# A change to a kernel

A Trainium2 kernel in raw Bass. Each change is traced through the code before it is run; then its result is given, and at the end why.

## The inputs

From the reference program:

~~~python
kernel_name = 'mk_seq_postln_d1_jaxref_r8_1f2560'
_drawn_inputs = setup_inputs
def setup_inputs(seed: int=0):
    np.random.seed(seed)
    _w = jnp.asarray
    def _L0_attn_setup():
        import jax, jax.numpy as jnp
        import numpy as np
        import math
        NUM_HEADS = 16
        key = jax.random.key(seed)
        ks = jax.random.split(key, 5)
        B, S, D = (2, 256, 256)
        scale = 1.0 / math.sqrt(D)
        return {'x': jax.random.normal(ks[0], (B, S, D), dtype=jnp.float32), 'Wq': jax.random.normal(ks[1], (D, D), dtype=jnp.float32) * scale, 'Wk': jax.random.normal(ks[2], (D, D), dtype=jnp.float32) * scale, 'Wv': jax.random.normal(ks[3], (D, D), dtype=jnp.float32) * scale, 'Wp': jax.random.normal(ks[4], (D, D), dtype=jnp.float32) * scale}
    _L0_attn_in = _L0_attn_setup()
    def _L0_ffn_setup():
        import jax, jax.numpy as jnp
        import numpy as np
        H, I, E, K = (256, 96, 8, 2)
        NUM_LOADED = 8
        key = jax.random.key(seed)
        ks = jax.random.split(key, 5)
        scale = 0.02
        return {'hidden_states': jax.random.normal(ks[0], (2, 128, H), dtype=jnp.float32), 'router_w': jax.random.normal(ks[1], (E, H), dtype=jnp.float32) * scale, 'gate_w': jax.random.normal(ks[2], (E, I, H), dtype=jnp.float32) * scale, 'up_w': jax.random.normal(ks[3], (E, I, H), dtype=jnp.float32) * scale, 'down_w': jax.random.normal(ks[4], (E, H, I), dtype=jnp.float32) * scale}
    _L0_ffn_in = _L0_ffn_setup()
    _d = {'L0_attn_x': _L0_attn_in['x'], 'L0_attn_Wq': _L0_attn_in['Wq'], 'L0_attn_Wk': _L0_attn_in['Wk'], 'L0_attn_Wv': _L0_attn_in['Wv'], 'L0_attn_Wp': _L0_attn_in['Wp'], 'L0_ffn_router_w': _L0_ffn_in['router_w'], 'L0_ffn_gate_w': _L0_ffn_in['gate_w'], 'L0_ffn_up_w': _L0_ffn_in['up_w'], 'L0_ffn_down_w': _L0_ffn_in['down_w']}
    _x0 = _d['L0_attn_x']
    _d['L0_attn_x'] = jax.random.normal(jax.random.fold_in(jax.random.key(seed), 1), (2, 512, 256), dtype=_x0.dtype)
    del _x0
    return _d
def setup_inputs(seed=0):
    import zlib
    import numpy as np
    out = dict(_drawn_inputs(seed))
    spreads = {}
    factors = {'L0_ffn_router_w': 8.0,
     'L0_ffn_gate_w': 7.777,
     'L0_ffn_up_w': 7.713,
     'L0_ffn_down_w': 7.692}
    for name, (base, spread) in spreads.items():
        noise = np.random.default_rng([zlib.crc32(name.encode()), seed]).standard_normal(out[name].shape)
        drawn = base * np.exp(spread * noise) if base else spread * noise
        out[name] = jnp.asarray(drawn.astype(out[name].dtype))
    for name, factor in factors.items():
        out[name] = (out[name] * factor).astype(out[name].dtype)
    return out
~~~

## The kernel

This version passes the check below. Parts that the changes do not touch are left out, as marked.

~~~python
from contextlib import ExitStack
import concourse.bass as bass
from concourse import mybir
F32 = mybir.dt.float32
F32R = mybir.dt.float32r
BF16 = mybir.dt.bfloat16
U32 = mybir.dt.uint32
ALU = mybir.AluOpType
ACT = mybir.ActivationFunctionType
AX = mybir.AxisListType
P = 128
B, S, D = 2, 512, 256
H, HD = 16, 16
KC = D // P
NT = S // P
QH = 4
NQ = H // QH
G = B * NQ
E, I = 8, 96
EI = E * I
FC = EI // P
EPS = 1e-5
SCALE = HD ** -0.5
MASKED = -1e30
STACK = 4 * HD
MAXROW = 96
SLOTS = 3
SEG = [0, 512, 896, 1152]
PTW = 1280
VW = 32
UNITS1 = [(3, [h]) for h in range(4)] + [(2, [h]) for h in range(4)] + [(1, [0, 1]), (1, [2, 3]), (0, [0, 1, 2, 3])]
UNITS2 = [(3 - t, hs) for t, hs in UNITS1]
NU = len(UNITS1)
CONSTS = 7 + 2 * SLOTS
CONSTS_ALL = CONSTS + E + 7
MASK_AFTER = [4, 8, 10, 11]
def make_plan():
    plan = [("PROJ", 0, n) for n in range(4)] + [("V", 0, n) for n in range(4)]
    first = [("S1", 0, u) for u in range(NU)] + [("NM", 0, 0)]
    rest = [("PROJ", 1, n) for n in range(4)] + [("V", 1, n) for n in range(4)]
    while rest or first:
        plan += first[:2]
        plan += rest[:1]
        first, rest = first[2:], rest[1:]
    for i in range(G + 1):
        extra = []
        if i == NQ + 1:
            extra = [("OTR", 0, 0), ("OTR", 0, 1), ("Y", 0, 0), ("Y", 0, 1), ("LN1", 0, 0), ("XT", 0, 0), ("XT", 0, 1),
                     ("RL", 0, 0), ("RT", 0, 0), ("RC", 0, 0)]
        for u in range(NU):
            if i + 1 < G:
                plan.append(("S1", i + 1, u))
            if i >= 1 and u in (0, 2, 4, 6):
                plan.append(("PV", i - 1, u // 2))
            if i < G and u % 2:
                plan.append(("S2", i, u // 2))
            if extra and u >= 1:
                plan.append(extra.pop(0))
        if i >= 1:
            plan.append(("OC", i - 1, 0))
        if i + 1 < G:
            plan.append(("NM", i + 1, 0))
        if i < G:
            for u in range(5, NU):
                plan.append(("S2", i, u))
                if u == 7 and i >= 1:
                    plan.append(("OT", i - 1, 0))
        else:
            plan.append(("OT", i - 1, 0))
    late = [("OTR", 1, 0), ("OTR", 1, 1), ("Y", 1, 0), ("Y", 1, 1), ("LN1", 1, 0), ("XT", 1, 0), ("XT", 1, 1),
            ("RL", 1, 0), ("RT", 1, 0), ("RC", 1, 0)]
    for b in range(B):
        for c in range(FC):
            plan.append(("GU", b, c))
            if b == 0:
                plan += late[:2]
                late = late[2:]
            if c >= 1:
                plan.append(("DN", b, c - 1))
        plan.append(("DN", b, FC - 1))
        plan.append(("LN2", b, 0))
    return plan
PLAN = make_plan()
MISC = {s: n for n, s in enumerate([s for s in PLAN if s[0] in ("OT", "OTR", "Y", "XT", "RL", "RT", "RC")])}
PROJ_BANK = {s: n for n, s in enumerate([s for s in PLAN if s[0] in ("PROJ", "V")])}
def layer_kernel(nc, xT_d, x_d, wqkv_d, wp_d, wr_d, wgu_d, wd_d, out_d):
    with ExitStack() as ctx:
        def sb(name, shape, dt=F32):
            return ctx.enter_context(nc.sbuf_tensor(name, shape, dt))
        def sem(name):
            return ctx.enter_context(nc.semaphore(name))
        early = sb("early", [P, 14 * 256])
        xT = early[:, 0:KC * B * S].rearrange("p (k n) -> p k n", k=KC)
        wqkv = early[:, KC * B * S:].rearrange("p (w k n) -> p w k n", w=3, k=KC)
        gu_raw = early[:, 0:KC * 2 * EI].rearrange("p (k n) -> p k n", k=KC)
        wp = sb("wp", [P, KC, D])
        wd_raw = sb("wd_raw", [P, FC, D])
        wr_raw = sb("wr_raw", [P, KC, E])
# ... lines 99 to 101 left out
        gu_hi = qk[0][:, 0:3].rearrange("p a k n -> p (a k n)").rearrange("p (k n) -> p k n", k=KC)
        gu_lo = qk[1][:, 0:3].rearrange("p a k n -> p (a k n)").rearrange("p (k n) -> p k n", k=KC)
        vv = sb("vv", [P, B * NT, H, VW])
        stacks = sb("stacks", [P, SLOTS, 2, QH, S], F32R)
        flat = [stacks[:, n].rearrange("p a h n -> p (a h n)") for n in range(SLOTS)]
        h_hl = flat[0][:, 0:3 * 2 * S].rearrange("p (r a n) -> p r a n", r=3, a=2)
        wd_hl = flat[2][:, 0:2 * FC * D].rearrange("p (a c n) -> p a c n", a=2, c=FC)
        pt = sb("pt", [P, 2, QH, PTW])
        temps = pt[:, 0].rearrange("p h n -> p (h n)")
        silu_g = temps[:, 0:2 * S].rearrange("p (r n) -> p r n", r=2)
        gated = temps[:, 2 * S:4 * S].rearrange("p (r n) -> p r n", r=2)
        hidden = temps[:, 4 * S:6 * S].rearrange("p (r n) -> p r n", r=2)
        ot = sb("ot", [P, 2, S])
# ... lines 115 to 138 left out
        identb = sb("identb", [P, P], BF16)
        maskb = sb("maskb", [P, P], BF16)
        spread = attnT[0:2 * E].rearrange("p k n -> p (k n)")[:, 0:EI]
        spread_r = sb("spread_r", [2 * E, EI], F32R)
        iota_e = sb("iota_e", [P, E])
        eps = sb("eps", [P, 1])
        bank = [ctx.enter_context(nc.psum_tensor(f"bank{n}", [P, 512], F32)) for n in range(8)]
        s1_bank, s2_bank, pv_bank, nm_bank, misc = bank[0:2], bank[2:4], bank[4:6], bank[6], bank[7]
        proj_bank = bank[2:6]
        up_bank, gate_bank, coef_bank, y_bank = bank[0:2], bank[2:4], bank[4], bank[5:7]
        ld_xT = [sem(f"ld_xT{b}") for b in range(B)]
        ld_wqkv, ld_wp, ld_x, ld_wr, ld_gu, ld_wd = (sem(n) for n in ("ld_wqkv", "ld_wp", "ld_x", "ld_wr", "ld_gu", "ld_wd"))
        consts = sem("consts")
        pool_own = sem("pool_own")
        proj = sem("proj")
        qk_hi = sem("qk_hi")
        qk_lo = sem("qk_lo")
        v_done = sem("v_done")
        filled = [sem(f"filled{n}") for n in range(SLOTS)]
        s1 = sem("s1")
        s1_read = sem("s1_read")
        nm_t = sem("nm_t")
        nm_hi = sem("nm_hi_done")
        nm_lo = sem("nm_lo_done")
        nm_in = sem("nm_in")
        s2 = sem("s2")
        exp_done = sem("exp_done")
        masked = sem("masked")
        pv = sem("pv")
        ot_copied = sem("ot_copied")
# ... lines 169 to 180 left out
        th_done = sem("th_done")
        coef_done = sem("coef_done")
        coefT_done = sem("coefT_done")
        gu_split = sem("gu_split")
        wd_split = sem("wd_split")
        gate = sem("gate")
        up = sem("up")
        silu_done = sem("silu_done")
        gated_done = sem("gated_done")
        hid = sem("hid")
        hid_hi = sem("hid_hi")
# ... lines 192 to 195 left out
        block = ctx.enter_context(nc.Block())
        @block.sync
        def _(sp):
            for b in range(B):
                sp.dma_start(xT[:, :, b * S:(b + 1) * S], xT_d[:, :, b * S:(b + 1) * S]).then_inc(ld_xT[b], 16)
                if b == 0:
                    sp.dma_start(wqkv, wqkv_d).then_inc(ld_wqkv, 16)
            sp.dma_start(x[:, :, :], x_d).then_inc(ld_x, 16)
            sp.dma_start(wp[:, :, :], wp_d).then_inc(ld_wp, 16)
            sp.dma_start(wr_raw[:, :, :], wr_d).then_inc(ld_wr, 16)
            sp.dma_start(wd_raw[:, :, :], wd_d).then_inc(ld_wd, 16)
            def fill(g):
                b, c, r = g // NQ, g % NQ // 2, 64 * (g % 2)
                sp.wait_ge(qk_lo, 4 * b + 2 * c + 2)
                sp.wait_ge(qk_hi, 4 * b + 2 * c + 2)
                if g >= SLOTS:
                    sp.wait_ge(s2, NU * (g - SLOTS + 1))
                for side, parts in ((0, (0, 1, 0, 1)), (1, (2, 2, 3, 3))):
                    for n, part in enumerate(parts):
                        sp.dma_start(stacks[HD * n:HD * n + HD, g % SLOTS, side, :, :].bitcast(F32),
                                     qk[b][r:r + 64, part, c, :].bitcast(F32)).then_inc(filled[g % SLOTS], 16)
            for step, g, u in PLAN:
                if step == "S1" and u == 0 and g == 0:
                    fill(0)
                if step == "V" and g == 1 and u == 0:
                    fill(1)
                    fill(2)
                if step == "NM":
                    sp.wait_ge(nm_hi, g + 1)
                    sp.wait_ge(nm_lo, g + 1)
                    for n in range(2):
                        sp.dma_start(stacks[MAXROW + n:MAXROW + n + 1, g % SLOTS, 1, :, :].bitcast(F32),
                                     nm[n][:, :].bitcast(F32)).then_inc(nm_in, 16)
                    if g == 0:
                        sp.wait_ge(proj, len(PROJ_BANK))
                        sp.dma_start(gu_raw, wgu_d).then_inc(ld_gu, 16)
                    if g >= 1 and g + 2 < G:
                        fill(g + 2)
                if step == "LN2":
                    sp.wait_ge(ln_done, 2 + g + 1)
                    sp.dma_start(out_d[:, g * NT:(g + 1) * NT, :], x[:, g * NT:(g + 1) * NT, :]).then_inc(stored, 16)
            sp.wait_ge(stored, 16 * B)
        @block.gpsimd
        def _(pool):
            made = 0
            def make(ins):
                nonlocal made
                made += 1
                ins.then_inc(consts, 1)
                pool.wait_ge(consts, made)
# ... lines 246 to 266 left out
            make(nc.gpsimd.tensor_copy(spread_r[:, :], spread[:, :]))
            pool.wait_ge(ld_wr, 16)
            make(nc.gpsimd.tensor_copy(wr[:, :, 0:E], wr_raw[:, :, :]))
            make(nc.gpsimd.tensor_tensor(wr[:, :, E:2 * E], wr_raw[:, :, :], wr[:, :, 0:E].bitcast(F32), ALU.subtract))
            assert made == CONSTS_ALL
            own = 0
            def split(hi, lo, raw, done):
                nonlocal own
                nc.gpsimd.tensor_copy(hi, raw).then_inc(pool_own, 1)
                own += 1
                pool.wait_ge(pool_own, own)
                nc.gpsimd.tensor_tensor(lo, raw, hi.bitcast(F32), ALU.subtract).then_inc(done, 1)
            for step, g, u in PLAN:
                if step == "S2" and u + 1 in MASK_AFTER:
                    j = MASK_AFTER.index(u + 1)
                    pool.wait_ge(exp_done, NU * g + u + 1)
                    v = pt[:, g % 2, :, SEG[j]:SEG[j] + P]
                    nc.gpsimd.affine_select(out=v, in_=v, compare_op=ALU.is_ge, fill=0.0, base=0,
                                            pattern=[[0, QH], [1, P]], channel_multiplier=-1).then_inc(masked, 1)
                    if g == 6 and j == 0:
                        pool.wait_ge(ld_gu, 16)
                        for n in range(SLOTS):
                            pool.wait_ge(filled[n], 128 * ((G - 1 - n) // SLOTS + 1))
                    if (g == 6 and j < 3) or (g == 7 and j < 3):
                        n = 3 * (g - 6) + j
                        for k in range(KC):
                            cols = slice(n * 256, n * 256 + 256)
                            split(gu_hi[:, k, cols], gu_lo[:, k, cols], gu_raw[:, k, cols], gu_split)
                    if g in (6, 7) and j == 3:
                        if g == 6:
                            pool.wait_ge(ld_wd, 16)
                        for c in range(3 * (g - 6), 3 * (g - 6) + 3):
                            split(wd_hl[:, 0, c, :], wd_hl[:, 1, c, :], wd_raw[:, c, :], wd_split)
                if step == "GU":
                    n = FC * g + u
                    pool.wait_ge(hid_hi, n + 1)
                    if n >= 3:
                        pool.wait_ge(down, n - 2)
                    nc.gpsimd.tensor_tensor(h_hl[:, n % 3, 1, :], hidden[:, n % 2, :], h_hl[:, n % 3, 0, :].bitcast(F32),
                                            ALU.subtract).then_inc(hid_lo, 1)
        @block.scalar
        def _(act):
            for step, g, u in PLAN:
                if step == "PROJ":
                    act.wait_ge(proj, PROJ_BANK[step, g, u] + 1)
                    nc.scalar.copy(qk[g][:, 2 * (u % 2), u // 2, :], proj_bank[PROJ_BANK[step, g, u] % 4][:, :]).then_inc(qk_hi, 1)
                elif step == "V":
                    act.wait_ge(proj, PROJ_BANK[step, g, u] + 1)
                    nc.scalar.copy(vv[:, g * NT + u, :, 0:HD],
                                   proj_bank[PROJ_BANK[step, g, u] % 4][:, 0:D].rearrange("p (h d) -> p h d", h=H)).then_inc(v_done, 1)
                elif step == "NM":
                    act.wait_ge(nm_t, g + 1)
                    if g >= 1:
                        act.wait_ge(nm_in, 32 * g)
                    nc.scalar.mul(nm[0][:, :], nm_bank[0:QH, :], -1.0).then_inc(nm_hi, 1)
                elif step == "S2":
                    j, heads = UNITS2[u]
                    w = S - P * j
                    n = NU * g + u
                    act.wait_ge(s2, n + 1)
                    if g >= 2 and u == 0:
                        act.wait_ge(pv, NT * (g - 1))
                    nc.scalar.activation(pt[:, g % 2, heads[0]:heads[-1] + 1, SEG[j]:SEG[j] + w],
                                         s2_bank[n % 2][:, 0:w * len(heads)].rearrange("p (h n) -> p h n", h=len(heads)),
                                         ACT.Exp, scale=SCALE).then_inc(exp_done, 1)
                elif step == "OC":
                    act.wait_ge(pv, NT * (g + 1))
                    if g >= 2:
                        act.wait_ge(m_full, MISC["OT", g - 2, 0] + 1)
                    nc.scalar.copy(ot[:, g % 2, :], pv_bank[g % 2][:, :]).then_inc(ot_copied, 1)
                elif step == "OTR":
                    act.wait_ge(m_full, MISC[step, g, u] + 1)
                    if g == 0 and u == 0:
                        act.wait_ge(consts, CONSTS_ALL)
                    nc.scalar.copy(attnT[:, u, :], misc[:, :]).then_inc(m_read, 1)
                elif step == "LN1":
                    act.wait_ge(stat_done, NT * (g + 1))
                    act.wait_ge(consts, CONSTS_ALL)
                    nc.scalar.activation(std[:, NT * g:NT * g + NT], mv[:, NT * g:NT * g + NT, 1], ACT.Sqrt,
                                         bias=eps[:, :]).then_inc(std_done, 1)
# ... lines 347 to 356 left out
                elif step == "RT":
                    act.wait_ge(gap_done, g + 1)
                    nc.scalar.activation(th[:, :], gap[:, :], ACT.Tanh, scale=0.5).then_inc(th_done, 1)
                elif step == "GU":
                    n = FC * g + u
                    act.wait_ge(gate, n + 1)
                    if n == 0:
                        act.wait_ge(pv, NT * G)
                    if n >= 2:
                        act.wait_ge(gated_done, n - 1)
                    nc.scalar.activation(silu_g[:, n % 2, :], gate_bank[n % 2][:, :], ACT.Silu).then_inc(silu_done, 1)
                    act.wait_ge(hid, n + 1)
                    if n >= 3:
                        act.wait_ge(down, n - 2)
                    nc.scalar.copy(h_hl[:, n % 3, 0, :], hidden[:, n % 2, :]).then_inc(hid_hi, 1)
        @block.vector
        def _(dve):
            own = 0
            def then(ins):
                nonlocal own
                own += 1
                ins.then_inc(dve_own, 1)
                dve.wait_ge(dve_own, own)
            def norm_stats(n):
                then(nc.vector.bn_stats(stats[:, n, :], x[:, n % (B * NT), :]))
                nc.vector.bn_aggr(mv[:, n, :], stats[:, n, :]).then_inc(stat_done, 1)
            def norm_apply(first, count):
                dve.wait_ge(std_done, first // NT + 1)
                then(nc.vector.reciprocal(rstd[:, first:first + NT], std[:, first:first + NT]))
                for n in range(first, first + NT):
                    t = n % (B * NT)
                    last = nc.vector.tensor_scalar(x[:, t, :], x[:, t, :], mv[:, n, 0:1], rstd[:, n:n + 1],
                                                   ALU.subtract, ALU.mult)
                last.then_inc(ln_done, 1)
            for step, g, u in PLAN:
                if step == "PROJ":
                    n = PROJ_BANK[step, g, u]
                    side = 2 * (u % 2)
                    dve.wait_ge(qk_hi, 4 * g + u + 1)
                    nc.vector.tensor_tensor(qk[g][:, side + 1, u // 2, :], proj_bank[n % 4][:, :],
                                            qk[g][:, side, u // 2, :].bitcast(F32), ALU.subtract).then_inc(qk_lo, 1)
                elif step == "S1":
                    t, heads = UNITS1[u]
                    w = P * (t + 1)
                    n = NU * g + u
                    dve.wait_ge(s1, n + 1)
                    nc.vector.tensor_reduce(mx[:, g % 2, t, heads[0]:heads[-1] + 1],
                                            s1_bank[n % 2][:, 0:w * len(heads)].rearrange("p (h n) -> p h n", h=len(heads)),
                                            AX.X, ALU.max).then_inc(s1_read, 1)
                elif step == "NM":
                    dve.wait_ge(nm_hi, g + 1)
                    nc.vector.scalar_tensor_tensor(out=nm[1][:, :], in0=nm_bank[0:QH, :], scalar=-1.0,
                                                   in1=nm[0][:, :].bitcast(F32), op0=ALU.mult,
                                                   op1=ALU.subtract).then_inc(nm_lo, 1)
                elif step == "OT":
                    m = misc[:, :].rearrange("p (t h c) -> p t h c", t=NT, h=QH)
                    dve.wait_ge(m_full, MISC[step, g, u] + 1)
                    if g == NQ:
                        dve.wait_ge(m_full, MISC["OTR", 0, 1] + 1)
# ... lines 416 to 483 left out
                elif step == "RC":
                    dve.wait_ge(m_full, MISC[step, g, u] + 1)
                    nc.vector.tensor_copy(coefT[:, g, :], misc[0:2 * E, :]).then_inc(coefT_done, 1)
                    dve.wait_ge(coefT_done, g + 1)
                    dve.sem_inc(m_read, 1)
                elif step == "GU":
                    n = FC * g + u
                    dve.wait_ge(silu_done, n + 1)
                    dve.wait_ge(up, n + 1)
                    nc.vector.tensor_tensor(gated[:, n % 2, :], up_bank[n % 2][:, :], silu_g[:, n % 2, :],
                                            ALU.mult).then_inc(gated_done, 1)
                    dve.wait_ge(gated_done, n + 1)
                    if n >= 2:
                        dve.wait_ge(hid_lo, n - 1)
                    nc.vector.tensor_tensor(hidden[:, n % 2, :], coef_bank[:, :], gated[:, n % 2, :],
                                            ALU.mult).then_inc(hid, 1)
        @block.tensor
        def _(pe):
            def misc_free(step):
                if MISC[step] >= 1:
                    pe.wait_ge(m_read, MISC[step])
            for step, g, u in PLAN:
                if step in ("PROJ", "V"):
                    n = PROJ_BANK[step, g, u]
                    if n == 0:
                        pe.wait_ge(ld_wqkv, 16)
                    if n == 0 or step == "PROJ" and g == 1 and u == 0:
                        pe.wait_ge(ld_xT[g], 16)
                    before = [s for s, m in PROJ_BANK.items() if m == n - 4]
                    if before and before[0][0] == "PROJ":
                        pe.wait_ge(qk_lo, 4 * before[0][1] + before[0][2] + 1)
                    elif before:
                        pe.wait_ge(v_done, 4 * before[0][1] + before[0][2] + 1)
                    for k in range(KC):
                        if step == "PROJ":
# ... lines 519 to 525 left out
                elif step == "S1":
# ... lines 527 to 529 left out
                    if u == 0:
                        pe.wait_ge(filled[g % SLOTS], 128 * (g // SLOTS + 1))
                    if n == 0:
                        pe.wait_ge(consts, CONSTS)
                    if n >= 2:
                        pe.wait_ge(s1_read, n - 1)
                    for m, h in enumerate(heads):
                        nc.tensor.matmul(s1_bank[n % 2][:, m * w:m * w + w], stacks[0:MAXROW, g % SLOTS, 1, h, t * P:t * P + P],
                                         stacks[0:MAXROW, g % SLOTS, 0, h, 0:w], start=True, stop=False)
                        last = nc.tensor.matmul(s1_bank[n % 2][:, m * w + w - P:m * w + w], identb[:, :], maskb[:, :],
                                                start=False, stop=True)
                    last.then_inc(s1, 1)
                elif step == "NM":
                    pe.wait_ge(s1_read, NU * (g + 1))
                    if g >= 1:
                        pe.wait_ge(nm_lo, g)
                    for t in range(NT):
                        last = nc.tensor.transpose(nm_bank[0:QH, t * P:t * P + P], mx[:, g % 2, t, :], ident[:, :])
                    last.then_inc(nm_t, 1)
                elif step == "S2":
                    j, heads = UNITS2[u]
                    w = S - P * j
                    n = NU * g + u
                    if u == 0:
                        pe.wait_ge(nm_in, 32 * (g + 1))
                    if n == 0:
                        pe.wait_ge(qk_lo, 8)
                        pe.wait_ge(v_done, 8)
                    if n >= 2:
                        pe.wait_ge(exp_done, n - 1)
                    for m, h in enumerate(heads):
                        last = nc.tensor.matmul(s2_bank[n % 2][:, m * w:m * w + w],
# ... lines 562 to 564 left out
                elif step == "PV":
                    j = u
                    pe.wait_ge(masked, NT * g + j + 1)
                    if g >= 2 and j == 0:
                        pe.wait_ge(ot_copied, g - 1)
                    for h in range(QH):
                        last = nc.tensor.matmul(pv_bank[g % 2][32 * h:32 * h + VW, j * P:S],
                                                vv[:, g // NQ * NT + j, g % NQ * QH + h, :],
                                                pt[:, g % 2, h, SEG[j]:SEG[j] + S - P * j],
                                                start=(j == 0), stop=(j == NT - 1))
                    last.then_inc(pv, 1)
                elif step == "OT":
                    misc_free((step, g, u))
                    pe.wait_ge(ot_copied, g + 1)
                    for t in range(NT):
                        last = nc.tensor.transpose(misc[:, t * P:t * P + P], ot[:, g % 2, t * P:t * P + P], ident[:, :])
# ... lines 581 to 623 left out
                elif step == "GU":
                    n = FC * g + u
                    if n == 0:
                        pe.wait_ge(gu_split, KC * 6)
                        pe.wait_ge(exp_done, NU * G)
                        pe.wait_ge(s1_read, NU * G)
                        pe.wait_ge(ot_copied, G)
                        pe.wait_ge(nm_lo, G)
                    if u == 0:
                        pe.wait_ge(x1T_done, KC * (g + 1))
                    if n >= 2:
                        pe.wait_ge(silu_done, n - 1)
                        pe.wait_ge(gated_done, n - 1)
                    for dst, col in ((gate_bank[n % 2], u * P), (up_bank[n % 2], EI + u * P)):
                        for k in range(KC):
                            for w, part in ((gu_lo, 0), (gu_hi, 1), (gu_hi, 0)):
                                last = nc.tensor.matmul(dst[:, :], w[:, k, col:col + P], x1T[:, part, g, k, :],
                                                        start=(k == 0 and w is gu_lo), stop=(k == KC - 1 and w is gu_hi and part == 0))
                        if dst is gate_bank[n % 2]:
                            last.then_inc(gate, 1)
                    if u == 0:
                        pe.wait_ge(coefT_done, g + 1)
                    if n >= 1:
                        pe.wait_ge(hid, n)
                    nc.tensor.matmul(coef_bank[:, :], spread_r[:, u * P:u * P + P], coefT[:, g, :],
                                     start=True, stop=True).then_inc(up, 1)
                elif step == "DN":
                    n = FC * g + u
                    pe.wait_ge(hid_hi, n + 1)
                    pe.wait_ge(hid_lo, n + 1)
                    if n == 0:
                        pe.wait_ge(wd_split, FC)
                    if u == 0 and g >= 1:
                        pe.wait_ge(y_read, 2 * g)
                    for t in range(NT):
                        for part, w in ((1, 0), (0, 1), (0, 0)):
# ... lines 660 to 664 left out
def kernel(L0_attn_x, L0_attn_Wq, L0_attn_Wk, L0_attn_Wv, L0_attn_Wp, L0_ffn_router_w, L0_ffn_gate_w, L0_ffn_up_w, L0_ffn_down_w):
# ... lines 666 to 668 left out
    def rows(a):
        return np.ascontiguousarray(a.reshape(-1, P, a.shape[1]).transpose(1, 0, 2))
    def by_group(w):
        return w.T.reshape(D, NQ, QH, HD).transpose(0, 1, 3, 2).reshape(D, D)
    x = np.asarray(L0_attn_x).reshape(B * S, D)
    wq, wk, wv, wp = (np.asarray(w) for w in (L0_attn_Wq, L0_attn_Wk, L0_attn_Wv, L0_attn_Wp))
    gate, up, down = (np.asarray(w) for w in (L0_ffn_gate_w, L0_ffn_up_w, L0_ffn_down_w))
# ... lines 676 to 683 left out
    aps = [nc.dram_tensor(n + "_dram", a.shape, mybir.dt.from_np(a.dtype), kind="ExternalInput").ap() for n, a in arrays.items()]
    out = nc.dram_tensor("out_dram", [P, B * NT, D], F32, kind="ExternalOutput").ap()
# ... lines 686 to 689 left out
~~~

## The check

Each version is built for the chip and then run in the instruction-level simulator with its race detector on. The run must end, and the outputs must be finite and agree with the reference within bounds. A version can fail by a data race, a semaphore race, a deadlock, NaN or inf, wrong values, a read of memory that it has not written, or a refusal by the build. The simulator fills memory that was never written with NaN and refuses most reads of bytes that still belong to an earlier tile.

## Change 1, to the kernel above

~~~diff
--- before.py
+++ after.py
@@ -34,51 +34,52 @@
 CONSTS = 7 + 2 * SLOTS
 CONSTS_ALL = CONSTS + E + 7
 MASK_AFTER = [4, 8, 10, 11]
+LEAD = NU + 5
+def chain(b):
+    return [("OTR", b, 0), ("OTR", b, 1), ("Y", b, 0), ("Y", b, 1), ("LN1", b, 0), ("XT", b, 0), ("XT", b, 1),
+            ("RL", b, 0), ("RT", b, 0), ("RC", b, 0)]
 def make_plan():
     plan = [("PROJ", 0, n) for n in range(4)] + [("V", 0, n) for n in range(4)]
-    first = [("S1", 0, u) for u in range(NU)] + [("NM", 0, 0)]
-    rest = [("PROJ", 1, n) for n in range(4)] + [("V", 1, n) for n in range(4)]
-    while rest or first:
-        plan += first[:2]
-        plan += rest[:1]
-        first, rest = first[2:], rest[1:]
-    for i in range(G + 1):
-        extra = []
-        if i == NQ + 1:
-            extra = [("OTR", 0, 0), ("OTR", 0, 1), ("Y", 0, 0), ("Y", 0, 1), ("LN1", 0, 0), ("XT", 0, 0), ("XT", 0, 1),
-                     ("RL", 0, 0), ("RT", 0, 0), ("RC", 0, 0)]
-        for u in range(NU):
-            if i + 1 < G:
-                plan.append(("S1", i + 1, u))
-            if i >= 1 and u in (0, 2, 4, 6):
-                plan.append(("PV", i - 1, u // 2))
-            if i < G and u % 2:
-                plan.append(("S2", i, u // 2))
-            if extra and u >= 1:
-                plan.append(extra.pop(0))
-        if i >= 1:
-            plan.append(("OC", i - 1, 0))
-        if i + 1 < G:
-            plan.append(("NM", i + 1, 0))
-        if i < G:
-            for u in range(5, NU):
-                plan.append(("S2", i, u))
-                if u == 7 and i >= 1:
-                    plan.append(("OT", i - 1, 0))
-        else:
-            plan.append(("OT", i - 1, 0))
-    late = [("OTR", 1, 0), ("OTR", 1, 1), ("Y", 1, 0), ("Y", 1, 1), ("LN1", 1, 0), ("XT", 1, 0), ("XT", 1, 1),
-            ("RL", 1, 0), ("RT", 1, 0), ("RC", 1, 0)]
-    for b in range(B):
-        for c in range(FC):
-            plan.append(("GU", b, c))
-            if b == 0:
-                plan += late[:2]
-                late = late[2:]
-            if c >= 1:
-                plan.append(("DN", b, c - 1))
-        plan.append(("DN", b, FC - 1))
-        plan.append(("LN2", b, 0))
+    second = [("PROJ", 1, n) for n in range(4)] + [("V", 1, n) for n in range(4)]
+    links = []
+    for s in range(G * NU + LEAD):
+        if s < G * NU:
+            plan.append(("S1", s // NU, s % NU))
+        if s >= 2 and second:
+            plan.append(second.pop(0))
+        if s >= NU and s % NU == 0 and s <= G * NU:
+            plan.append(("NM", s // NU - 1, 0))
+        if s >= LEAD:
+            g, u = divmod(s - LEAD, NU)
+            plan.append(("S2", g, u))
+            if g >= 1 and u in (2, 4, 6, 8):
+                plan.append(("PV", g - 1, u // 2 - 1))
+            if g >= 1 and u == 9:
+                plan.append(("OC", g - 1, 0))
+            if g >= 1 and u == 10:
+                plan.append(("OT", g - 1, 0))
+                if g == NQ:
+                    links = chain(0)
+            if links and u % 2 and u < 10:
+                plan.append(links.pop(0))
+            if g in (1, 2, 3) and u in (1, 3, 5, 7):
+                plan.append(("GH", 0, 4 * (g - 1) + u // 2))
+    plan += links
+    links = chain(1)
+    plan += [("PV", G - 1, j) for j in range(NT)] + [("OC", G - 1, 0), ("GU", 0, 0), ("OT", G - 1, 0)]
+    n_links = {1: 2, 2: 3, 3: 0, 4: 3, 5: 1, 6: 0, 7: 1}
+    for n in range(1, B * FC + 3):
+        if n < B * FC:
+            plan.append(("GU", n // FC, n % FC))
+        for _ in range(n_links.get(n, 0)):
+            plan.append(links.pop(0))
+        if n - 1 < B * FC:
+            plan.append(("CB", (n - 1) // FC, (n - 1) % FC))
+        if 0 <= n - 2 < B * FC:
+            plan.append(("DN", (n - 2) // FC, (n - 2) % FC))
+            if (n - 2) % FC == FC - 1:
+                plan.append(("LN2", (n - 2) // FC, 0))
+    assert not links
     return plan
 PLAN = make_plan()
 MISC = {s: n for n, s in enumerate([s for s in PLAN if s[0] in ("OT", "OTR", "Y", "XT", "RL", "RT", "RC")])}
@@ -143,11 +144,16 @@
         iota_e = sb("iota_e", [P, E])
         eps = sb("eps", [P, 1])
         bank = [ctx.enter_context(nc.psum_tensor(f"bank{n}", [P, 512], F32)) for n in range(8)]
-        s1_bank, s2_bank, pv_bank, nm_bank, misc = bank[0:2], bank[2:4], bank[4:6], bank[6], bank[7]
-        proj_bank = bank[2:6]
-        up_bank, gate_bank, coef_bank, y_bank = bank[0:2], bank[2:4], bank[4], bank[5:7]
+        s1_bank, s2_bank, pv_bank, nm_bank, misc = bank[0:3], bank[3:5], bank[5], bank[6], bank[7]
+        proj_bank = bank[3:7]
+        ffn_bank, coef_bank, y_bank = bank[0:3], bank[6], bank[3:5]
+        def gate_bank(n):
+            return ffn_bank[2 * n % 3]
+        def up_bank(n):
+            return ffn_bank[(2 * n + 1) % 3]
         ld_xT = [sem(f"ld_xT{b}") for b in range(B)]
-        ld_wqkv, ld_wp, ld_x, ld_wr, ld_gu, ld_wd = (sem(n) for n in ("ld_wqkv", "ld_wp", "ld_x", "ld_wr", "ld_gu", "ld_wd"))
+        ld_wp, ld_x, ld_wr, ld_gu, ld_wd = (sem(n) for n in ("ld_wp", "ld_x", "ld_wr", "ld_gu", "ld_wd"))
+        ld_w = [sem(f"ld_w{n}") for n in "qkv"]
         consts = sem("consts")
         pool_own = sem("pool_own")
         proj = sem("proj")
@@ -181,10 +187,12 @@
         th_done = sem("th_done")
         coef_done = sem("coef_done")
         coefT_done = sem("coefT_done")
+        gu_hi_done = sem("gu_hi_done")
         gu_split = sem("gu_split")
         wd_split = sem("wd_split")
         gate = sem("gate")
         up = sem("up")
+        coefs = sem("coefs")
         silu_done = sem("silu_done")
         gated_done = sem("gated_done")
         hid = sem("hid")
@@ -196,14 +204,9 @@
         block = ctx.enter_context(nc.Block())
         @block.sync
         def _(sp):
-            for b in range(B):
-                sp.dma_start(xT[:, :, b * S:(b + 1) * S], xT_d[:, :, b * S:(b + 1) * S]).then_inc(ld_xT[b], 16)
-                if b == 0:
-                    sp.dma_start(wqkv, wqkv_d).then_inc(ld_wqkv, 16)
-            sp.dma_start(x[:, :, :], x_d).then_inc(ld_x, 16)
-            sp.dma_start(wp[:, :, :], wp_d).then_inc(ld_wp, 16)
-            sp.dma_start(wr_raw[:, :, :], wr_d).then_inc(ld_wr, 16)
-            sp.dma_start(wd_raw[:, :, :], wd_d).then_inc(ld_wd, 16)
+            sp.dma_start(xT[:, :, 0:S], xT_d[:, :, 0:S]).then_inc(ld_xT[0], 16)
+            sp.dma_start(wqkv[:, 0], wqkv_d[:, 0]).then_inc(ld_w[0], 16)
+            sp.dma_start(wqkv[:, 2], wqkv_d[:, 2]).then_inc(ld_w[2], 16)
             def fill(g):
                 b, c, r = g // NQ, g % NQ // 2, 64 * (g % 2)
                 sp.wait_ge(qk_lo, 4 * b + 2 * c + 2)
@@ -214,12 +217,15 @@
                     for n, part in enumerate(parts):
                         sp.dma_start(stacks[HD * n:HD * n + HD, g % SLOTS, side, :, :].bitcast(F32),
                                      qk[b][r:r + 64, part, c, :].bitcast(F32)).then_inc(filled[g % SLOTS], 16)
+            fill(0)
+            sp.dma_start(xT[:, :, S:2 * S], xT_d[:, :, S:2 * S]).then_inc(ld_xT[1], 16)
+            fill(1)
+            fill(2)
+            sp.dma_start(x[:, :, :], x_d).then_inc(ld_x, 16)
+            sp.dma_start(wp[:, :, :], wp_d).then_inc(ld_wp, 16)
+            sp.dma_start(wr_raw[:, :, :], wr_d).then_inc(ld_wr, 16)
+            sp.dma_start(wd_raw[:, :, :], wd_d).then_inc(ld_wd, 16)
             for step, g, u in PLAN:
-                if step == "S1" and u == 0 and g == 0:
-                    fill(0)
-                if step == "V" and g == 1 and u == 0:
-                    fill(1)
-                    fill(2)
                 if step == "NM":
                     sp.wait_ge(nm_hi, g + 1)
                     sp.wait_ge(nm_lo, g + 1)
@@ -229,8 +235,8 @@
                     if g == 0:
                         sp.wait_ge(proj, len(PROJ_BANK))
                         sp.dma_start(gu_raw, wgu_d).then_inc(ld_gu, 16)
-                    if g >= 1 and g + 2 < G:
-                        fill(g + 2)
+                if step == "S2" and u == NU - 1 and g + SLOTS < G:
+                    fill(g + SLOTS)
                 if step == "LN2":
                     sp.wait_ge(ln_done, 2 + g + 1)
                     sp.dma_start(out_d[:, g * NT:(g + 1) * NT, :], x[:, g * NT:(g + 1) * NT, :]).then_inc(stored, 16)
@@ -270,12 +276,7 @@
             make(nc.gpsimd.tensor_tensor(wr[:, :, E:2 * E], wr_raw[:, :, :], wr[:, :, 0:E].bitcast(F32), ALU.subtract))
             assert made == CONSTS_ALL
             own = 0
-            def split(hi, lo, raw, done):
-                nonlocal own
-                nc.gpsimd.tensor_copy(hi, raw).then_inc(pool_own, 1)
-                own += 1
-                pool.wait_ge(pool_own, own)
-                nc.gpsimd.tensor_tensor(lo, raw, hi.bitcast(F32), ALU.subtract).then_inc(done, 1)
+            pieces = [(k, slice(n * 256, n * 256 + 256)) for k in range(KC) for n in range(6)]
             for step, g, u in PLAN:
                 if step == "S2" and u + 1 in MASK_AFTER:
                     j = MASK_AFTER.index(u + 1)
@@ -283,21 +284,25 @@
                     v = pt[:, g % 2, :, SEG[j]:SEG[j] + P]
                     nc.gpsimd.affine_select(out=v, in_=v, compare_op=ALU.is_ge, fill=0.0, base=0,
                                             pattern=[[0, QH], [1, P]], channel_multiplier=-1).then_inc(masked, 1)
-                    if g == 6 and j == 0:
-                        pool.wait_ge(ld_gu, 16)
+                    if g == 5 and j == 0:
                         for n in range(SLOTS):
                             pool.wait_ge(filled[n], 128 * ((G - 1 - n) // SLOTS + 1))
-                    if (g == 6 and j < 3) or (g == 7 and j < 3):
-                        n = 3 * (g - 6) + j
-                        for k in range(KC):
-                            cols = slice(n * 256, n * 256 + 256)
-                            split(gu_hi[:, k, cols], gu_lo[:, k, cols], gu_raw[:, k, cols], gu_split)
-                    if g in (6, 7) and j == 3:
-                        if g == 6:
+                    if g >= 5:
+                        for k, cols in pieces[4 * (g - 5) + j:4 * (g - 5) + j + 1]:
+                            n = 4 * (g - 5) + j
+                            pool.wait_ge(gu_hi_done, n + 1)
+                            nc.gpsimd.tensor_tensor(gu_lo[:, k, cols], gu_raw[:, k, cols], gu_hi[:, k, cols].bitcast(F32),
+                                                    ALU.subtract).then_inc(gu_split, 1)
+                    if g >= 6 and j >= 1:
+                        c = 3 * (g - 6) + j - 1
+                        if c == 0:
                             pool.wait_ge(ld_wd, 16)
-                        for c in range(3 * (g - 6), 3 * (g - 6) + 3):
-                            split(wd_hl[:, 0, c, :], wd_hl[:, 1, c, :], wd_raw[:, c, :], wd_split)
-                if step == "GU":
+                        nc.gpsimd.tensor_copy(wd_hl[:, 0, c, :], wd_raw[:, c, :]).then_inc(pool_own, 1)
+                        own += 1
+                        pool.wait_ge(pool_own, own)
+                        nc.gpsimd.tensor_tensor(wd_hl[:, 1, c, :], wd_raw[:, c, :], wd_hl[:, 0, c, :].bitcast(F32),
+                                                ALU.subtract).then_inc(wd_split, 1)
+                if step == "CB":
                     n = FC * g + u
                     pool.wait_ge(hid_hi, n + 1)
                     if n >= 3:
@@ -306,6 +311,7 @@
                                             ALU.subtract).then_inc(hid_lo, 1)
         @block.scalar
         def _(act):
+            act.dma_start(wqkv[:, 1], wqkv_d[:, 1]).then_inc(ld_w[1], 16)
             for step, g, u in PLAN:
                 if step == "PROJ":
                     act.wait_ge(proj, PROJ_BANK[step, g, u] + 1)
@@ -314,6 +320,14 @@
                     act.wait_ge(proj, PROJ_BANK[step, g, u] + 1)
                     nc.scalar.copy(vv[:, g * NT + u, :, 0:HD],
                                    proj_bank[PROJ_BANK[step, g, u] % 4][:, 0:D].rearrange("p (h d) -> p h d", h=H)).then_inc(v_done, 1)
+                elif step == "GH":
+                    if u == 0:
+                        act.wait_ge(ld_gu, 16)
+                        act.wait_ge(filled[0], 256)
+                        act.wait_ge(filled[1], 128)
+                        act.wait_ge(filled[2], 128)
+                    k, cols = u // 6, slice(u % 6 * 256, u % 6 * 256 + 256)
+                    nc.scalar.copy(gu_hi[:, k, cols], gu_raw[:, k, cols]).then_inc(gu_hi_done, 1)
                 elif step == "NM":
                     act.wait_ge(nm_t, g + 1)
                     if g >= 1:
@@ -333,7 +347,7 @@
                     act.wait_ge(pv, NT * (g + 1))
                     if g >= 2:
                         act.wait_ge(m_full, MISC["OT", g - 2, 0] + 1)
-                    nc.scalar.copy(ot[:, g % 2, :], pv_bank[g % 2][:, :]).then_inc(ot_copied, 1)
+                    nc.scalar.copy(ot[:, g % 2, :], pv_bank[:, :]).then_inc(ot_copied, 1)
                 elif step == "OTR":
                     act.wait_ge(m_full, MISC[step, g, u] + 1)
                     if g == 0 and u == 0:
@@ -364,7 +378,11 @@
                         act.wait_ge(pv, NT * G)
                     if n >= 2:
                         act.wait_ge(gated_done, n - 1)
-                    nc.scalar.activation(silu_g[:, n % 2, :], gate_bank[n % 2][:, :], ACT.Silu).then_inc(silu_done, 1)
+                    nc.scalar.activation(silu_g[:, n % 2, :], gate_bank(n)[:, :], ACT.Silu).then_inc(silu_done, 1)
+                    if n == B * FC - 1:
+                        nc.scalar.preload_act_table(ACT.Sqrt)
+                elif step == "CB":
+                    n = FC * g + u
                     act.wait_ge(hid, n + 1)
                     if n >= 3:
                         act.wait_ge(down, n - 2)
@@ -401,7 +419,7 @@
                     n = NU * g + u
                     dve.wait_ge(s1, n + 1)
                     nc.vector.tensor_reduce(mx[:, g % 2, t, heads[0]:heads[-1] + 1],
-                                            s1_bank[n % 2][:, 0:w * len(heads)].rearrange("p (h n) -> p h n", h=len(heads)),
+                                            s1_bank[n % 3][:, 0:w * len(heads)].rearrange("p (h n) -> p h n", h=len(heads)),
                                             AX.X, ALU.max).then_inc(s1_read, 1)
                 elif step == "NM":
                     dve.wait_ge(nm_hi, g + 1)
@@ -489,9 +507,14 @@
                 elif step == "GU":
                     n = FC * g + u
                     dve.wait_ge(silu_done, n + 1)
+                    if n >= 2:
+                        dve.wait_ge(hid, n - 1)
                     dve.wait_ge(up, n + 1)
-                    nc.vector.tensor_tensor(gated[:, n % 2, :], up_bank[n % 2][:, :], silu_g[:, n % 2, :],
+                    nc.vector.tensor_tensor(gated[:, n % 2, :], up_bank(n)[:, :], silu_g[:, n % 2, :],
                                             ALU.mult).then_inc(gated_done, 1)
+                elif step == "CB":
+                    n = FC * g + u
+                    dve.wait_ge(coefs, n + 1)
                     dve.wait_ge(gated_done, n + 1)
                     if n >= 2:
                         dve.wait_ge(hid_lo, n - 1)
@@ -505,8 +528,8 @@
             for step, g, u in PLAN:
                 if step in ("PROJ", "V"):
                     n = PROJ_BANK[step, g, u]
-                    if n == 0:
-                        pe.wait_ge(ld_wqkv, 16)
+                    if g == 0 and (step == "PROJ" and u < 2 or step == "V" and u == 0):
+                        pe.wait_ge(ld_w[1 - u % 2 if step == "PROJ" else 2], 16)
                     if n == 0 or step == "PROJ" and g == 1 and u == 0:
                         pe.wait_ge(ld_xT[g], 16)
                     before = [s for s, m in PROJ_BANK.items() if m == n - 4]
@@ -531,17 +554,20 @@
                         pe.wait_ge(filled[g % SLOTS], 128 * (g // SLOTS + 1))
                     if n == 0:
                         pe.wait_ge(consts, CONSTS)
-                    if n >= 2:
-                        pe.wait_ge(s1_read, n - 1)
+                    if n >= 3:
+                        pe.wait_ge(s1_read, n - 2)
                     for m, h in enumerate(heads):
-                        nc.tensor.matmul(s1_bank[n % 2][:, m * w:m * w + w], stacks[0:MAXROW, g % SLOTS, 1, h, t * P:t * P + P],
+                        nc.tensor.matmul(s1_bank[n % 3][:, m * w:m * w + w], stacks[0:MAXROW, g % SLOTS, 1, h, t * P:t * P + P],
                                          stacks[0:MAXROW, g % SLOTS, 0, h, 0:w], start=True, stop=False)
-                        last = nc.tensor.matmul(s1_bank[n % 2][:, m * w + w - P:m * w + w], identb[:, :], maskb[:, :],
+                        last = nc.tensor.matmul(s1_bank[n % 3][:, m * w + w - P:m * w + w], identb[:, :], maskb[:, :],
                                                 start=False, stop=True)
                     last.then_inc(s1, 1)
                 elif step == "NM":
                     pe.wait_ge(s1_read, NU * (g + 1))
-                    if g >= 1:
+                    if g == 0:
+                        pe.wait_ge(qk_lo, 8)
+                        pe.wait_ge(v_done, 8)
+                    else:
                         pe.wait_ge(nm_lo, g)
                     for t in range(NT):
                         last = nc.tensor.transpose(nm_bank[0:QH, t * P:t * P + P], mx[:, g % 2, t, :], ident[:, :])
@@ -552,9 +578,6 @@
                     n = NU * g + u
                     if u == 0:
                         pe.wait_ge(nm_in, 32 * (g + 1))
-                    if n == 0:
-                        pe.wait_ge(qk_lo, 8)
-                        pe.wait_ge(v_done, 8)
                     if n >= 2:
                         pe.wait_ge(exp_done, n - 1)
                     for m, h in enumerate(heads):
@@ -565,10 +588,10 @@
                 elif step == "PV":
                     j = u
                     pe.wait_ge(masked, NT * g + j + 1)
-                    if g >= 2 and j == 0:
-                        pe.wait_ge(ot_copied, g - 1)
+                    if g >= 1 and j == 0:
+                        pe.wait_ge(ot_copied, g)
                     for h in range(QH):
-                        last = nc.tensor.matmul(pv_bank[g % 2][32 * h:32 * h + VW, j * P:S],
+                        last = nc.tensor.matmul(pv_bank[32 * h:32 * h + VW, j * P:S],
                                                 vv[:, g // NQ * NT + j, g % NQ * QH + h, :],
                                                 pt[:, g % 2, h, SEG[j]:SEG[j] + S - P * j],
                                                 start=(j == 0), stop=(j == NT - 1))
@@ -625,34 +648,36 @@
                     n = FC * g + u
                     if n == 0:
                         pe.wait_ge(gu_split, KC * 6)
-                        pe.wait_ge(exp_done, NU * G)
                         pe.wait_ge(s1_read, NU * G)
-                        pe.wait_ge(ot_copied, G)
-                        pe.wait_ge(nm_lo, G)
                     if u == 0:
                         pe.wait_ge(x1T_done, KC * (g + 1))
-                    if n >= 2:
-                        pe.wait_ge(silu_done, n - 1)
-                        pe.wait_ge(gated_done, n - 1)
-                    for dst, col in ((gate_bank[n % 2], u * P), (up_bank[n % 2], EI + u * P)):
+                    for dst, col, done in ((gate_bank(n), u * P, gate), (up_bank(n), EI + u * P, up)):
+                        if done is gate and n >= 2:
+                            pe.wait_ge(gated_done, n - 1)
+                        if done is up and n >= 1:
+                            pe.wait_ge(silu_done, n)
                         for k in range(KC):
                             for w, part in ((gu_lo, 0), (gu_hi, 1), (gu_hi, 0)):
                                 last = nc.tensor.matmul(dst[:, :], w[:, k, col:col + P], x1T[:, part, g, k, :],
                                                         start=(k == 0 and w is gu_lo), stop=(k == KC - 1 and w is gu_hi and part == 0))
-                        if dst is gate_bank[n % 2]:
-                            last.then_inc(gate, 1)
+                        last.then_inc(done, 1)
+                elif step == "CB":
+                    n = FC * g + u
+                    if n == 0:
+                        pe.wait_ge(nm_lo, G)
                     if u == 0:
                         pe.wait_ge(coefT_done, g + 1)
                     if n >= 1:
                         pe.wait_ge(hid, n)
                     nc.tensor.matmul(coef_bank[:, :], spread_r[:, u * P:u * P + P], coefT[:, g, :],
-                                     start=True, stop=True).then_inc(up, 1)
+                                     start=True, stop=True).then_inc(coefs, 1)
                 elif step == "DN":
                     n = FC * g + u
                     pe.wait_ge(hid_hi, n + 1)
                     pe.wait_ge(hid_lo, n + 1)
                     if n == 0:
                         pe.wait_ge(wd_split, FC)
+                        pe.wait_ge(exp_done, NU * G)
                     if u == 0 and g >= 1:
                         pe.wait_ge(y_read, 2 * g)
                     for t in range(NT):
~~~

### Trace

1. The hunks, in order.
- `make_plan`: new order, `LEAD` = 11 + 5 = 16, `chain(b)`, new steps GH and CB; S2 of unit s − 16 follows S1 of unit s.
- Banks: `s1_bank` 0–2, `s2_bank` 3–4, `pv_bank` 5, `proj_bank` 3–6, `ffn_bank` 0–2, `coef_bank` 6, `y_bank` 3–4; `ld_w[0..2]` replaces `ld_wqkv`.
- New semaphores `gu_hi_done`, `coefs`.
- SP: loads reordered, `fill(0..2)` first, `fill(g + SLOTS)` moved to the last S2 unit of g.
- GpSimd: `split` removed; `gu_lo` pieces at g = 5, 6, 7; `wd_hl` pieces at g = 6, 7; `hid_lo` step under CB.
- ScalarE: DMA of `wqkv[:, 1]`; GH copy into `gu_hi`; single `pv_bank`; Silu from `gate_bank(n)`; `preload_act_table`; CB.
- VectorE: `s1_bank[n % 3]`; GU and CB separated.
- TensorE: weight waits, three S1 banks, `qk_lo`/`v_done` waits moved to NM 0, PV wait, GU waits reduced, CB, `exp_done` wait in DN.

2. Plan positions. S1(g, u) stands at s = 11g + u, S2(g, u) at s = 11g + u + 16, NM(g) at s = 11(g + 1), after the S1 of that s. Batch 1's PROJ and V stand at s = 2..9. GH n = 4(g − 1) + u // 2 follows S2(g, u) for g = 1..3, u = 1, 3, 5, 7: GH 0 at s = 28, GH 3 at 34, GH 4 at 39, GH 11 at 56. SP issues `fill(3)` at s = 26, `fill(4)` at 37, `fill(7)` at 70.

3. Weight loads. PROJ(0,0) waits `ld_w[1]`, PROJ(0,1) `ld_w[0]`, V(0,0) `ld_w[2]`. In `fill`, side 1 takes parts 2, 3, which odd u writes, and side 1 is the stationary S1 operand, sliced by tile t as queries; index 0 for odd u fits that. The matmul lines are left out. SP's `fill(0)` needs `qk_lo` ≥ 2, from PROJ(0,0) and (0,1), whose loads are all issued before it. `ld_xT[1]` follows `fill(0)` and precedes `fill(1)`, `fill(2)` (`qk_lo` ≥ 2, ≥ 4), so no wait depends on a later DMA.

4. Banks 3–6 at the start. NM(0) writes bank 6 after `pe.wait_ge(qk_lo, 8)` and `pe.wait_ge(v_done, 8)`; `qk_lo` itself follows `qk_hi`. S2(0,0) and PV(0,0) are later matmuls, and the Trainium skill, page "PSUM — Partial Sum Buffer", states that matmuls start and complete in program order. S1 unit n reuses the bank of n − 3, whose read makes `s1_read` = n − 2, exactly the value awaited.

5. What does GH overwrite? `gu_hi = qk[0][:, 0:3]` flattened and cut into KC = 2 halves: 3 parts × 2 chunks × 512 = 3072 columns, 1536 per k. In `qk[0]`, part a, chunk c begins at 1024a + 512c. GH n writes k = n // 6, columns 256(n % 6), flat 256n..256n + 256. So GH 0, 1 cover part 0, c = 0; GH 2 and 3 cover part 0, c = 1 (512–1023); GH 6, 7 part 1, c = 1; GH 10, 11 part 2, c = 1; all on 128 partitions.

6. Who reads `qk[0]`? `fill(g)` for g = 0..3 (b = 0): c = 0, 0, 1, 1 and r = 0, 64, 0, 64. `fill(3)` reads `qk[0][64:128, part, 1, :]` for parts 0–3. Each fill is 8 DMAs × 16 = 128 on `filled[g % 3]`, so `fill(3)` takes `filled[0]` from 128 to 256. GH 0 waits `filled[0]` ≥ 256, `filled[1]` ≥ 128, `filled[2]` ≥ 128: all four fills have landed. Could a later fill satisfy these values? `fill(6)` waits `s2` ≥ 44 and `fill(4)` waits `s2` ≥ 22; S2 unit 14 already needs `exp_done` ≥ 13 but unit 15 needs 14, and ScalarE issues exp 13 (S2(1,2)) only after GH 0's waits pass. So neither `fill(4)` nor `fill(6)` starts earlier, and the waits are exact.

7. Does GH 0 stall forever? `fill(3)` needs `s2` ≥ 11 (s = 26) and SP first passes NM(1) at s = 22; all stand before s = 28 on every engine. `ld_gu` is issued at NM(0) after `proj` ≥ 16, so `gu_raw` overwrites `early` after its last reader. `gu_lo` lies in `qk[1]`; GpSimd waits at g = 5, j = 0 (s = 74) for `filled` = 384, 384, 256, the last from `fill(7)` at s = 70. Pieces n = 0..11 match GH n (k = n // 6) and wait `gu_hi_done` ≥ n + 1, giving `gu_split` = 12 = KC · 6.

8. `stacks` slot reuse. `fill(g + 3)` waits `s2` ≥ 11(g + 1), after which S1(g) and S2(g) have both finished with the slot. The NM(g) DMA writes rows 96, 97 of slot g % 3; for g = 3 it comes after `fill(3)`'s wait in SP's stream. `wd_hl` lies in slot 2, last used by group 5; its first write, g = 6, j = 1, follows `exp_done` ≥ 74, hence S2(5). `h_hl` lies in slot 0, last used by group 6; CB 0 on ScalarE follows every exp.

9. `mx[:, g % 2]`. S1(g + 2, 0) at s = 11g + 22 reduces into the half that NM(g) transposed at s = 11g + 11; the reduce waits on `s1`, raised by a later matmul than those transposes. `nm`: VectorE writes `nm[1]` after `nm_hi` ≥ g + 1, which follows `nm_in` ≥ 32g.

10. `pt` and `pv_bank`. Exp(g, 0) waits `pv` ≥ 4(g − 1), PV(g − 2), placed one round earlier. PV(g, 0) waits `ot_copied` ≥ g; OC(g − 1) stands at u = 9 of round g, PV(g, 0) at u = 2 of round g + 1. PV(7, 0) follows OC(6). `temps` aliases `pt[:, 0]`; the first Silu keeps `act.wait_ge(pv, NT * G)`.

11. Chains. `links` is set at g = 4, u = 10; five pops each in rounds 5 and 6 (u = 1, 3, 5, 7, 9) empty it. `n_links` sums to 10. GU(1,0), n = 6, needs `x1T_done` ≥ 4: XT(1,0) and XT(1,1) are links 6 and 7, popped at n = 4 (after 2 + 3). RC 1 is popped at n = 7 ahead of CB 6, which waits `coefT_done` ≥ 2. OT(4) at round 5, u = 10 follows OTR(0,1) at u = 3. The VectorE lines for OT to RT and part of TensorE's are left out.

12. FFN banks. Gate n uses 2n % 3, up n (2n + 1) % 3: 0, 1 | 2, 0 | 1, 2 | 0, 1. Gate n reuses up n − 2, awaited by `gated_done` ≥ n − 1; up n reuses gate n − 1, awaited by `silu_done` ≥ n. Gate 1 takes bank 2 after `s1_read` ≥ 88. `gated[n % 2]` is rewritten after `hid` ≥ n − 1, from CB(n − 2), earlier in the plan.

13. Removed GU waits. `exp_done` guarded the S2 banks, now `y_bank`: DN 0 waits `exp_done` ≥ 88. `nm_lo` guarded bank 6: CB 0 waits `nm_lo` ≥ 8. `ot_copied` guarded the PV banks; bank 5 is not reused. CB n waits `down` ≥ n − 2 from DN(n − 3), which stands before it; DN 6 waits `y_read` after LN2(0) is placed.

14. `preload_act_table(ACT.Sqrt)` has no memory operand and follows the last Silu; the Trainium skill does not say whether the build accepts the call, and its definition is not among the printed lines. The GH `nc.scalar.copy` moves SBUF to SBUF, legal for ScalarE, with a destination of the `qk` dtype as in PROJ. The DMA from ScalarE is a plain copy.

15. Weighing. No race, cycle or miscount was found. The riskiest new access is GH's write into `qk[0]` while fills read it, closed by `act.wait_ge(filled[0], 256)` with the two waits beside it. The remaining doubt lies in the table preload and in the omitted chain lines under the new order. The forecast is a pass.

Verdict before the run: it passes the check (chance of passing: 62 in 100).

### Result

The version passed the check.

## Why change 1 passed

A near version deadlocked:

~~~text
DeadlockException: Deadlock detected!
simulate(): machine quiescent with 73 timeline(s) still parked — deadlock:
  core 0 I-1441: parked on SemWait { wait: SyncWait { sync_type: semaphore, id: 115, ant_name: Some("v_done"), wait_mode: sem_ge_imm, wait_value: Some(8), wait_reg: None }, receive_overhead_ns: 29 }
  core 0 I-252: parked on SemWait { wait: SyncWait { sync_type: semaphore, id: 126, ant_name: Some("exp_done"), wait_mode: sem_ge_imm, wait_value: Some(4), wait_reg: None }, receive_overhead_
~~~

From that version to this one:

~~~diff
--- before.py
+++ after.py
@@ -46,5 +46,5 @@
         if s < G * NU:
             plan.append(("S1", s // NU, s % NU))
-        if s % 2 and second:
+        if s >= 2 and second:
             plan.append(second.pop(0))
         if s >= NU and s % NU == 0 and s <= G * NU:
~~~

The tightest place is the pair of waits that the change moved from the first S2 to NM(0) on TensorE: `pe.wait_ge(qk_lo, 8)` and `pe.wait_ge(v_done, 8)`. The rule comes from the code: every engine walks `PLAN` as one stream, so a wait cannot be met by work that depends on an instruction placed after it on the same engine. `v_done` counts ScalarE copies of V matmuls that TensorE itself issues.

The line `if s >= 2 and second:` places batch 1's eight PROJ and V steps at s = 2..9, ahead of NM(0) at s = 11, so both counts reach 8.

The near version has `if s % 2 and second:`, which places them at s = 1, 3, ..., 15. PROJ(1,3) at s = 7 still gives `qk_lo` 8. V(1,1) at s = 11 precedes NM(0), but V(1,2) and V(1,3) at s = 13 and 15 stand behind it, so `v_done` stops at 6. The message shows I-1441 parked on `v_done` with value 8, likely this wait, the only printed one with that value. I-252 on `exp_done` 4 is likely GpSimd's first mask wait, starved because no S2 runs.

In the original kernel the same waits stood at S2 `n == 0`, after all V steps. On a chip: not run.

The trace in hindsight. One phrase of step 7 holds only in time: `fill(7)` is the last fill issued and takes `filled[1]` to 384, while the 256 on `filled[2]` comes from `fill(5)`. Step 2 held the deciding fact, "PROJ and V stand at s = 2..9" against NM(0) at s = 11. Step 4 quoted the moved waits only as a guard for the reuse of banks 3–6 and did not test whether the count of 8 can be reached; step 15 named GH's write as the riskiest place instead. Steps 3, 5 and 11 rested on left-out lines (projection matmuls, shape of `qk`, chain code), as did the `y_read` remark in step 13. The result settles, for build and simulator, that `preload_act_table` is accepted and that the chain steps run in the new order.

To carry over. When a change to a raw Bass plan moves a counted wait earlier or respaces the steps that feed it, list the plan position of every producer and check that those on the waiting engine's own stream all stand before the wait.
